# A change to a kernel

A Trainium2 kernel in Tile for eight cores. Each change is traced through the code before it is run; then its result is given, and at the end why.

## The reference

~~~python
import numpy as np
import jax
import jax.numpy as jnp
def _softmax(x, axis=-1):
    return jax.nn.softmax(x, axis=axis)
def _gelu(x):
    return jax.nn.gelu(x, approximate=True)
def _silu(x):
    return jax.nn.silu(x)
def _sigmoid(x):
    return jax.nn.sigmoid(x)
def _layernorm(x, axis=-1, eps=1e-5):
    m = jnp.mean(x, axis=axis, keepdims=True)
    v = jnp.var(x, axis=axis, keepdims=True)
    return (x - m) / jnp.sqrt(v + eps)
def _scatter_add(tgt, idx, src, axis=0):
    return tgt.at[idx].add(src)
def _segment_sum(src, seg, n):
    return jax.ops.segment_sum(src, seg, n)
kernel_name = 'mk_conv_seq_d1_conv_nchw512_5f3a53'
def setup_float32(seed: int = 0):
    np.random.seed(seed)
    _w = jnp.asarray
    def _rec_inputs():
        import jax
        import jax.numpy as jnp
        _gk = jax.random.key(0)
        x = 7.22e-05 + 1 * jax.random.normal(jax.random.fold_in(_gk, 1), (16, 512, 32, 32), jnp.float32)
        return x
    x = _rec_inputs()
    def _L0_conv_setup():
        import jax, jax.numpy as jnp
        import numpy as np
        import math
        GROUPS = 32
        EPS = 1e-05
        NUM_HEADS = 8
        def group_norm(x, gamma, beta):
            B, C, T = x.shape
            xg = x.reshape(B, GROUPS, C // GROUPS, T)
            mean = xg.mean(axis=(2, 3), keepdims=True)
            var = xg.var(axis=(2, 3), keepdims=True)
            xn = (xg - mean) * jax.lax.rsqrt(var + EPS)
            return xn.reshape(B, C, T) * gamma[None, :, None] + beta[None, :, None]
        def qkv_attention(qkv, num_heads):
            B, C3, T = qkv.shape
            split = C3 // (3 * num_heads)
            q, k, v = jnp.split(qkv, 3, axis=1)
            scale = 1.0 / math.sqrt(math.sqrt(split))
            q = (q * scale).reshape(B * num_heads, split, T)
            k = (k * scale).reshape(B * num_heads, split, T)
            v = v.reshape(B * num_heads, split, T)
            w = jnp.einsum('bct,bcs->bts', q, k)
            w = jax.nn.softmax(w.astype(jnp.float32), axis=-1).astype(w.dtype)
            out = jnp.einsum('bts,bcs->bct', w, v)
            return out.reshape(B, -1, T)
        key = jax.random.key(0)
        ks = jax.random.split(key, 6)
        B, C, H, W = (16, 512, 32, 32)
        x = jax.random.normal(ks[0], (B, C, H, W), dtype=jnp.float32)
        gamma = jnp.ones((C,), jnp.float32)
        beta = jnp.zeros((C,), jnp.float32)
        w_qkv = jax.random.normal(ks[1], (3 * C, C), jnp.float32) * (1.0 / math.sqrt(C))
        b_qkv = jax.random.normal(ks[2], (3 * C,), jnp.float32) * 0.01
        w_proj = jax.random.normal(ks[3], (C, C), jnp.float32) * (1.0 / math.sqrt(C))
        b_proj = jax.random.normal(ks[4], (C,), jnp.float32) * 0.01
        return {'x': x, 'gamma': gamma, 'beta': beta, 'w_qkv': w_qkv, 'b_qkv': b_qkv, 'w_proj': w_proj, 'b_proj': b_proj}
    _L0_conv_all = _L0_conv_setup()
    _L0_conv_in = {k: v for k, v in _L0_conv_all.items() if k in ('gamma', 'beta', 'w_qkv', 'b_qkv', 'w_proj', 'b_proj', )}
    del _L0_conv_all
    return {
        "x": x,
        "L0_conv_gamma": _L0_conv_in["gamma"],
        "L0_conv_beta": _L0_conv_in["beta"],
        "L0_conv_w_qkv": _L0_conv_in["w_qkv"],
        "L0_conv_b_qkv": _L0_conv_in["b_qkv"],
        "L0_conv_w_proj": _L0_conv_in["w_proj"],
        "L0_conv_b_proj": _L0_conv_in["b_proj"],
    }
def reference_float32(x, L0_conv_gamma, L0_conv_beta, L0_conv_w_qkv, L0_conv_b_qkv, L0_conv_w_proj, L0_conv_b_proj):
    import jax
    import jax.numpy as jnp
    def _L0_conv_ref(x, gamma, beta, w_qkv, b_qkv, w_proj, b_proj):
        import jax, jax.numpy as jnp
        import numpy as np
        import math
        GROUPS = 32
        EPS = 1e-05
        NUM_HEADS = 8
        def group_norm(x, gamma, beta):
            B, C, T = x.shape
            xg = x.reshape(B, GROUPS, C // GROUPS, T)
            mean = xg.mean(axis=(2, 3), keepdims=True)
            var = xg.var(axis=(2, 3), keepdims=True)
            xn = (xg - mean) * jax.lax.rsqrt(var + EPS)
            return xn.reshape(B, C, T) * gamma[None, :, None] + beta[None, :, None]
        def qkv_attention(qkv, num_heads):
            B, C3, T = qkv.shape
            split = C3 // (3 * num_heads)
            q, k, v = jnp.split(qkv, 3, axis=1)
            scale = 1.0 / math.sqrt(math.sqrt(split))
            q = (q * scale).reshape(B * num_heads, split, T)
            k = (k * scale).reshape(B * num_heads, split, T)
            v = v.reshape(B * num_heads, split, T)
            w = jnp.einsum('bct,bcs->bts', q, k)
            w = jax.nn.softmax(w.astype(jnp.float32), axis=-1).astype(w.dtype)
            out = jnp.einsum('bts,bcs->bct', w, v)
            return out.reshape(B, -1, T)
        b, c = (x.shape[0], x.shape[1])
        spatial = x.shape[2:]
        xf = x.reshape(b, c, -1)
        xn = group_norm(xf, gamma, beta)
        qkv = jnp.einsum('oc,bct->bot', w_qkv, xn) + b_qkv[None, :, None]
        h = qkv_attention(qkv, NUM_HEADS)
        h = jnp.einsum('oc,bct->bot', w_proj, h) + b_proj[None, :, None]
        return (xn + h).reshape(b, c, *spatial)
    def _gn(v, G=32, eps=1e-5):
        B_, C_, H_, W_ = v.shape
        g = v.reshape(B_, G, C_ // G, H_, W_)
        m = jnp.mean(g, axis=(2, 3, 4), keepdims=True)
        s = jnp.var(g, axis=(2, 3, 4), keepdims=True)
        return ((g - m) / jnp.sqrt(s + eps)).reshape(v.shape)
    def _ln_c(v, eps=1e-6):
        m = jnp.mean(v, axis=1, keepdims=True)
        s = jnp.var(v, axis=1, keepdims=True)
        return (v - m) / jnp.sqrt(s + eps)
    def _ln_t(v, eps=1e-5):
        m = jnp.mean(v, axis=-1, keepdims=True)
        s = jnp.var(v, axis=-1, keepdims=True)
        return (v - m) / jnp.sqrt(s + eps)
    def _to_tokens(v):
        B_, C_, H_, W_ = v.shape
        return v.reshape(B_, C_, H_ * W_).transpose(0, 2, 1)
    def _from_tokens(t, like):
        B_, C_, H_, W_ = like.shape
        return t.transpose(0, 2, 1).reshape(B_, C_, H_, W_)
    x = _L0_conv_ref(x, L0_conv_gamma, L0_conv_beta, L0_conv_w_qkv, L0_conv_b_qkv, L0_conv_w_proj, L0_conv_b_proj)
    return x
_drawn_inputs = setup_float32
def setup_float32(seed=0):
    import zlib
    import numpy as np
    out = dict(_drawn_inputs(seed))
    spreads = {'L0_conv_gamma': (1.0, 0.2), 'L0_conv_beta': (0.0, 0.1)}
    factors = {'L0_conv_b_qkv': 5.983, 'L0_conv_b_proj': 6.11}
    for name, (base, spread) in spreads.items():
        noise = np.random.default_rng([zlib.crc32(name.encode()), seed]).standard_normal(out[name].shape)
        drawn = base * np.exp(spread * noise) if base else spread * noise
        out[name] = jnp.asarray(drawn.astype(out[name].dtype))
    for name, factor in factors.items():
        out[name] = (out[name] * factor).astype(out[name].dtype)
    return out
def setup_inputs():
    return {k: jnp.asarray(v).astype(jnp.bfloat16) for k, v in setup_float32(0).items()}
def reference(**inputs):
    out = reference_float32(**{k: v.astype(jnp.float32) for k, v in inputs.items()})
    return jax.tree.map(lambda v: v.astype(jnp.bfloat16), out)
~~~

## The kernel

This version passes the check below.

~~~python
import concourse.bass as bass
from concourse import mybir
from concourse.libnrt import (
    PhysicalAddress,
    get_dma_mask_from_physical,
    logical_to_physical_core_id,
)
F32 = mybir.dt.float32
BF = mybir.dt.bfloat16
AF = mybir.ActivationFunctionType
ALU = mybir.AluOpType
ENG = mybir.EngineType
NCORES = 8
EPS = 1e-5
SAFE = 512.0
def input_shard_spec():
    return {}
def _rank0_route(arm):
    me = arm.logical % NCORES
    p0 = logical_to_physical_core_id(arm.logical - me, arm.node_id_4)
    return me, p0, PhysicalAddress.from_phys(p0).pnc
def _arrivals(arm, p0):
    total = 0
    for r in range(1, NCORES):
        src = logical_to_physical_core_id(arm.logical + r, arm.node_id_4)
        total += bin(get_dma_mask_from_physical(src, p0)).count("1")
    return total
def kernel(tc, ins, outs):
    nc = tc.nc
    x = ins["x"]
    gamma, beta = ins["L0_conv_gamma"], ins["L0_conv_beta"]
    w_qkv, b_qkv = ins["L0_conv_w_qkv"], ins["L0_conv_b_qkv"]
    w_proj, b_proj = ins["L0_conv_w_proj"], ins["L0_conv_b_proj"]
    out = outs[0]
    xv = x[:, :, :, :].rearrange("b (ct p) h w -> b ct p (h w)", p=128)
    outv = out[:, :, :, :].rearrange("(r b) c h w -> b r c (h w)", b=2)
    recv = [nc.dram_tensor(f"recv_{i}", [8, 128, no, 512], BF) for i, no in enumerate((4, 4, 2, 2))]
    with (
        tc.sbuf_pool(name="cst", bufs=1) as cst,
        tc.sbuf_pool(name="work", bufs=2) as work,
        tc.psum_pool(name="ps", bufs=2) as ps,
    ):
        recv += [cst.tile([128, 8, 1026], BF, name="recv4")]
        recv += [cst.tile([128, 8, 256], BF, name=f"recv{i}") for i in range(5, 9)]
        coll = tc.collective(
            replica_groups=[list(range(NCORES))],
            shared_outs=[r[:] for r in recv],
            sems=9,
        )
        body(tc, nc, x, out, coll, cst, work, ps, xv, outv, gamma, beta, w_qkv, b_qkv,
             w_proj, b_proj, recv)
def body(tc, nc, x, out, coll, cst, work, ps, xv, outv, gamma, beta, w_qkv, b_qkv,
         w_proj, b_proj, recv):
    ident = cst.tile([128, 128], BF, name="ident")
    nc.gpsimd.memset(ident[:], 0.0)
    nc.gpsimd.affine_select(
        out=ident[:], in_=ident[:], compare_op=ALU.not_equal, fill=1.0, base=0,
        pattern=[[-1, 128]], channel_multiplier=1)
    gmat = cst.tile([128, 8, 16], F32, name="gmat")
    nc.gpsimd.memset(gmat[:], 1.0 / 16.0)
    nc.gpsimd.affine_select(
        out=gmat[:], in_=gmat[:], compare_op=ALU.is_ge, fill=0.0, base=0,
        pattern=[[-16, 8], [0, 16]], channel_multiplier=1)
    nc.gpsimd.affine_select(
        out=gmat[:], in_=gmat[:], compare_op=ALU.is_ge, fill=0.0, base=15,
        pattern=[[16, 8], [0, 16]], channel_multiplier=-1)
    xn = [cst.tile([128, 4, 1024], BF, name=f"xn{b}") for b in range(2)]
    prow = cst.tile([24, 128], BF, name="prow")
    par = cst.tile([128, 24], F32, name="par")
    parb = cst.tile([128, 24], BF, name="parb")
    wT = cst.tile([128, 4, 1536], BF, name="wT")
    wpT = cst.tile([128, 4, 512], BF, name="wpT")
    nhalf = cst.tile([128, 4], F32, name="nhalf")
    nc.gpsimd.memset(nhalf[:], -0.5)
    pids = {e: e.partition_id() for e in (nc.sync, nc.scalar)}
    def load_x(b, ct, eng):
        eng.dma_start(out=xn[b][:, ct, :],
                      in_=xv[bass.ds(pids[eng] * 2 + b, 1), ct, :, :].rearrange("o p f -> (o p) f"))
    load_x(0, 0, nc.sync)
    load_x(0, 1, nc.scalar)
    load_x(0, 2, nc.sync)
    load_x(0, 3, nc.scalar)
    for o in (512, 0, 1024):
        nc.sync.dma_start_transpose(out=wT[:, :, o:o + 512], in_=w_qkv[o:o + 512, :])
    nc.gpsimd.dma_start(out=prow[0:4, :], in_=gamma[:].rearrange("(k p) -> k p", p=128))
    nc.gpsimd.dma_start(out=prow[4:8, :], in_=beta[:].rearrange("(k p) -> k p", p=128))
    nc.gpsimd.dma_start(out=prow[8:20, :], in_=b_qkv[:].rearrange("(k p) -> k p", p=128))
    nc.gpsimd.dma_start(out=prow[20:24, :], in_=b_proj[:].rearrange("(k p) -> k p", p=128))
    for ct in range(4):
        load_x(1, ct, nc.sync)
    nc.sync.dma_start_transpose(out=wpT[:], in_=w_proj[:, :])
    vT = [cst.tile([128, 8, 8, 65], BF, name=f"vT{b}") for b in range(2)]
    for b in range(2):
        nc.gpsimd.memset(vT[b][:, :, :, 64:65], 1.0)
    def mm_tile(shape=(128, 512), dt=F32):
        return ps.tile(list(shape), dt, name="f", bufs=2)
    scr = cst.tile([128, 1024], BF, name="scr")
    gst = [dict(
        st=cst.tile([128, 4, 2, 6], F32, name=f"bnst{b}"),
        mv=cst.tile([128, 4, 2], F32, name=f"mv{b}"),
        sq=cst.tile([128, 4], F32, name=f"sq{b}"),
        sa=cst.tile([128, 4], F32, name=f"sa{b}"),
        sb=cst.tile([128, 4], F32, name=f"sb{b}"),
    ) for b in range(2)]
    def gn_aggr(b, ct):
        t = gst[b]
        nc.vector.bn_aggr(t["mv"][:, ct, :], t["st"][:, ct, :, :].rearrange("p a b -> p (a b)"))
    def gn_stats(b, ct, halves=(0, 1), agg=True):
        for h in halves:
            nc.vector.bn_stats(gst[b]["st"][:, ct, h, :], xn[b][:, ct, h * 512:(h + 1) * 512])
        if agg and 1 in halves:
            gn_aggr(b, ct)
    def gn_sq(b, *sls):
        t = gst[b]
        for sl in sls:
            nc.vector.tensor_tensor(t["sq"][:, sl], t["mv"][:, sl, 0], t["mv"][:, sl, 0], ALU.mult)
        for sl in sls:
            nc.vector.tensor_tensor(t["mv"][:, sl, 1], t["mv"][:, sl, 1], t["sq"][:, sl], ALU.add)
    def gn_stats_act(b, ct, m):
        nc.scalar.activation(scr[:], xn[b][:, ct, :], (AF.Identity, AF.Square)[m],
                             scale=(1.0 / 1024, 1.0 / 32)[m], accum_out=gst[b]["mv"][:, ct, m:m + 1])
    def gn_coef(b):
        t = gst[b]
        mv, sq, sa, sb = t["mv"], t["sq"], t["sa"], t["sb"]
        gp = ps.tile([128, 4, 2], F32, name="f", bufs=2)
        nc.tensor.matmul(gp[:].rearrange("p a b -> p (a b)"), gmat[:].rearrange("p a b -> p (a b)"),
                         mv[:].rearrange("p a b -> p (a b)"), start=True, stop=True)
        nc.scalar.activation(sq[:], gp[:, :, 0], AF.Square)
        nc.vector.scalar_tensor_tensor(sa[:], gp[:, :, 1], EPS, sq[:], ALU.add, ALU.subtract)
        nc.vector.tensor_copy(sb[:], gp[:, :, 0])
        nc.gpsimd.tensor_tensor(sa[:], sa[:], nhalf[:], ALU.pow)
    def gn_coef2(b):
        t = gst[b]
        sa, sb = t["sa"], t["sb"]
        nc.vector.tensor_tensor(sb[:], sb[:], par[:, 0:4], ALU.mult)
        nc.vector.tensor_tensor(sb[:], sb[:], sa[:], ALU.mult)
        nc.vector.tensor_tensor(sa[:], sa[:], par[:, 0:4], ALU.mult)
        nc.vector.tensor_tensor(sb[:], par[:, 4:8], sb[:], ALU.subtract)
    def gn_apply(eng, b, ct, sl):
        t = gst[b]
        v = xn[b][:, ct, sl]
        if eng is nc.scalar:
            eng.activation(v, v, AF.Identity, scale=t["sa"][:, ct:ct + 1], bias=t["sb"][:, ct:ct + 1])
        else:
            eng.tensor_scalar(v, v, t["sa"][:, ct:ct + 1], t["sb"][:, ct:ct + 1], ALU.mult, ALU.add)
    q_t = {(b, p): None for b in range(2) for p in range(4)}
    k_t = dict(q_t)
    I16 = mybir.dt.int16
    kmx, qab = {}, {}
    def qk_mm(b, p, which, half):
        ot = which * 4 + p
        pt = mm_tile()
        for i, ct in enumerate((0, 1, 3, 2)):
            nc.tensor.matmul(pt[:], wT[:, ct, ot * 128:(ot + 1) * 128],
                             xn[b][:, ct, half * 512:(half + 1) * 512], start=i == 0, stop=i == 3)
        return pt
    def qk_out(pt, b, p, which, half, act=False):
        d = (q_t, k_t)[which]
        if d[b, p] is None:
            d[b, p] = work.tile([128, 1024], BF, name=f"{'qk'[which]}{p}", bufs=1)
        o = d[b, p][:, half * 512:(half + 1) * 512]
        bias = par[:, 8 + which * 4 + p:][:, 0:1]
        if act:
            nc.scalar.activation(o, pt[:], AF.Identity, bias=bias)
        else:
            nc.vector.tensor_scalar(o, pt[:], bias, None, ALU.add)
    def qk_chunk(b, p, which, half, act=False):
        qk_out(qk_mm(b, p, which, half), b, p, which, half, act)
    def kmax(b, p, half, eng=nc.gpsimd):
        if half == 0:
            kmx[b, p] = (work.tile([128, 2], F32, name="km", bufs=8), work.tile([128, 4], BF, name="kmm", bufs=8))
        m, mm = kmx[b, p]
        nc.vector.tensor_reduce(m[:, half:half + 1], k_t[b, p][:, half * 512:(half + 1) * 512],
                                mybir.AxisListType.X, ALU.max, apply_absolute_value=True)
        if half == 0:
            eng.tensor_scalar(mm[:, 0:2], hmask[:], m[:, 0:1], 1.0, ALU.mult, ALU.mult)
        else:
            eng.tensor_scalar(mm[:, 2:4], hmask[:], m[:, 1:2], 1.0, ALU.mult, ALU.mult)
    def qabs(b, p, half):
        qab[b, p, half] = work.tile([128, 512], BF, name="qab", bufs=6)
        nc.vector.tensor_scalar(qab[b, p, half][:].bitcast(I16),
                                q_t[b, p][:, half * 512:(half + 1) * 512].bitcast(I16), 0x7FFF, None,
                                ALU.bitwise_and)
    def ck_item(b, p, half):
        i = 8 * b + 2 * p + half
        bp = ps.tile([128, 4, 4], F32, name="f", bufs=2)
        for s in range(4):
            nc.tensor.matmul(bp[:, s, :], qab[b, p, half][:, s * 128:(s + 1) * 128], kmx[b, p][1][:],
                             start=True, stop=True)
        mx = work.tile([128, 1], F32, name="mxb", bufs=3)
        nc.vector.tensor_reduce(mx[:], bp[:].rearrange("p a b -> p (a b)"), mybir.AxisListType.X, ALU.max)
        nc.vector.tensor_scalar(sc[:, i:i + 1], mx[:], SAFE, 0.125, ALU.is_le, ALU.mult)
        q = q_t[b, p][:, half * 512:(half + 1) * 512]
        nc.vector.tensor_scalar(q, q, sc[:, i:i + 1], None, ALU.mult)
    def chunk(b, p, which, half):
        qk_chunk(b, p, which, half)
        (kmax if which else qabs)(b, p, half)
    def flag_item():
        nc.vector.tensor_reduce(stage_t[3][:, 1024:1025], sc[:], mybir.AxisListType.X, ALU.min)
        nc.vector.tensor_scalar(stage_t[3][:, 1024:1025], stage_t[3][:, 1024:1025], 0.1, None, ALU.is_ge)
    def v_chunk(b, tt):
        pt = mm_tile()
        for ct in range(4):
            nc.tensor.matmul(pt[:], xn[b][:, ct, tt * 128:(tt + 1) * 128],
                             wT[:, ct, 1024:1536], start=ct == 0, stop=ct == 3)
        nc.vector.tensor_copy(vT[b][:, tt, :, 0:64], pt[:].rearrange("p (h d) -> p h d", h=8))
    blocks = [(0, 0, 512), (0, 512, 512), (1, 0, 512), (1, 512, 256), (1, 768, 256)]
    units = [(k, p) for k in range(5) for p in range(4)]
    steps, first, last = [], [], []
    for u, (k, p) in enumerate(units):
        first.append(len(steps))
        steps += [(u, i) for i in range(8 if blocks[k][2] == 512 else 4)]
        last.append(len(steps) - 1)
    pT, hsb, hT = {}, {}, {}
    stage_t = [cst.tile([128, 4 * w + 2 * (k == 3)], BF, name=f"stage{k}") for k, (_, _, w) in enumerate(blocks)]
    stage = [t[:, 0:4 * w].rearrange("p (o t) -> p o t", o=4) for t, (_, _, w) in zip(stage_t, blocks)]
    nc.gpsimd.memset(stage_t[3][:, 1024:1026], 1.0)
    nc.gpsimd.memset(recv[4][:, :, 1024:1026], 1.0)
    ones = cst.tile([128, 1], F32, name="ones")
    nc.gpsimd.memset(ones[:], 1.0)
    sc = cst.tile([128, 16], F32, name="sc")
    hmask = cst.tile([128, 2], F32, name="hmask")
    nc.gpsimd.memset(hmask[:], 0.0)
    nc.gpsimd.memset(hmask[0:64, 0:1], 1.0)
    nc.gpsimd.memset(hmask[64:128, 1:2], 1.0)
    bpc = cst.tile([128, 4], F32, name="bpc")
    def ptv(u):
        w = blocks[units[u][0]][2]
        return pT[u][:].rearrange("p (s h t) -> p s h t", s=8, h=2)if w == 512 else \
            pT[u][:, 0:4096].rearrange("p (s h t) -> p s h t", s=8, h=2)
    def qk_step(u, i, sp=None):
        k, p = units[u]
        b, t0, w = blocks[k]
        n = 512 // w
        if i == 0:
            pT[u] = work.tile([128, 8192], BF, name="pT", bufs=3)
        if sp is None:
            sp = ps.tile([128, 2, 512], F32, name="s", bufs=3)
        for j in range(n):
            s = i * n + j
            for h in range(2):
                nc.tensor.matmul(sp[:, h, j * w:(j + 1) * w],
                                 k_t[b, p][64 * h:64 * h + 64, s * 128:(s + 1) * 128],
                                 q_t[b, p][64 * h:64 * h + 64, t0:t0 + w],
                                 start=True, stop=True)
        return lambda: nc.scalar.activation(
            ptv(u)[:, i * n:(i + 1) * n, :, :],
            sp[:].rearrange("p h (j t) -> p j h t", j=n), AF.Exp)
    def av_mm(pt, u, a, h, tt, s, start, stop):
        k, p = units[u]
        nc.tensor.matmul(pt[:, a, h, :], ptv(u)[:, s, h, tt * 128:(tt + 1) * 128],
                         vT[blocks[k][0]][:, s, 2 * p + h, :], start=start, stop=stop)
    def av_norm(pt, u, t2):
        rc = work.tile([128, 2, 2], F32, name="rc", bufs=4)
        nc.vector.reciprocal(rc[:], pt[:, :, :, 64])
        nc.vector.tensor_tensor(hsb[u][:, 2 * t2:2 * t2 + 2, :, :], pt[:, :, :, 0:64],
                                rc[:].unsqueeze(3).to_broadcast([128, 2, 2, 64]), ALU.mult)
    def av_tile(u, t2):
        if t2 == 0:
            hsb[u] = work.tile([128, 4, 2, 64], BF, name="hsb", bufs=3)
        return ps.tile([128, 2, 2, 65], F32, name="f", bufs=2)
    def av_item(u, t2):
        pt = av_tile(u, t2)
        for a in range(2):
            for h in range(2):
                for s in range(8):
                    av_mm(pt, u, a, h, 2 * t2 + a, s, s == 0, s == 7)
        av_norm(pt, u, t2)
    def tr_item(u):
        k, p = units[u]
        n = blocks[k][2] // 128
        pt = mm_tile((128, n, 128), BF)
        for tt in range(n):
            nc.tensor.transpose(pt[:, tt, :], hsb[u][:, tt, :, :].rearrange("p a b -> p (a b)"), ident[:])
        if k not in hT:
            hT[k] = work.tile([128, 4, 512], BF, name="hT", bufs=2)
        nc.vector.tensor_copy(hT[k][:, p, 0:n * 128], pt[:].rearrange("p a b -> p (a b)"))
    def proj_mm(pt, k, ot, p, **kw):
        nc.tensor.matmul(pt, wpT[:, p, ot * 128:(ot + 1) * 128], hT[k][:, p, 0:blocks[k][2]], **kw)
    def proj_chunk(k, ot):
        b, t0, w = blocks[k]
        pt = mm_tile((128, w))
        for p in range(4):
            proj_mm(pt[:], k, ot, p, start=p == 0, stop=p == 3)
        nc.vector.scalar_tensor_tensor(stage[k][:, ot, :], pt[:], bpc[:, ot:ot + 1],
                                       xn[b][:, ot, t0:t0 + w], ALU.add, ALU.add)
    def bias_item():
        pt = mm_tile((128, 4))
        for ot in range(4):
            for p in range(4):
                nc.tensor.matmul(pt[:, ot:ot + 1], wpT[:, p, ot * 128:(ot + 1) * 128],
                                 parb[:, 16 + p:17 + p], start=p == 0, stop=p == 3)
        nc.vector.tensor_tensor(bpc[:], pt[:], par[:, 20:24], ALU.add)
    pieces = [(0, 0, 4), (1, 0, 4), (2, 0, 2), (2, 2, 2), (3, 0, 4)] + [(4, ot, 1) for ot in range(4)]
    def send(piece):
        k, o0, no = pieces[piece]
        b, t0, w = blocks[k]
        own = stage[k][:, o0:o0 + no, :]
        src = stage_t[3][:] if k == 3 else stage[k][:, o0, :] if k == 4 else own
        ov = outv[b]
        buf = recv[piece]
        sem = cc.sems[piece]
        for arm in tc.SwitchCoreId([ENG.Pool, ENG.SP]):
            me, p0, pnc = _rank0_route(arm)
            if me:
                cc.remote_dma(buf[me] if k < 3 else buf[:, me, :], src, remote_sem=sem, pid=pnc,
                              routing_id=arm.pa.rid,
                              dma_engine_mask=get_dma_mask_from_physical(arm.pa.phys, p0))
            else:
                if piece == 0:
                    cc.wait_entry_barrier(synchronizes=[r[:] for r in recv])
                nc.sync.dma_start(
                    out=ov[0, o0 * 128:(o0 + no) * 128, t0:t0 + w].rearrange("(o p) t -> p o t", p=128),
                    in_=own)
                cc.wait_inc(sem, _arrivals(arm, p0), acquire=[buf[:]])
                for i in range(no):
                    o = ov[1:8, (o0 + i) * 128:(o0 + i + 1) * 128, t0:t0 + w]
                    if k < 3:
                        nc.sync.dma_start(out=o, in_=buf[1:8, :, i, :])
                    else:
                        nc.sync.dma_start(out=o.rearrange("r p t -> p r t"), in_=buf[:, 1:8, i * w:(i + 1) * w])
    def exact():
        ov = out[:, :, :, :].rearrange("b (ot p) h w -> b p ot (h w)", p=128)
        with tc.For_i(0, 2 * NCORES, 1) as bb:
            for ct in range(4):
                nc.sync.dma_start(out=xn[0][:, ct, :],
                                  in_=xv[bass.ds(bb, 1), ct, :, :].rearrange("o p f -> (o p) f"))
            for ct in range(4):
                gn_stats(0, ct)
            gn_sq(0, slice(0, 4))
            gn_coef(0)
            gn_coef2(0)
            for ct in range(4):
                gn_apply(nc.vector, 0, ct, slice(0, 1024))
            for d in (q_t, k_t):
                for p in range(4):
                    d[0, p] = None
            for p in range(4):
                for which in range(2):
                    for half in range(2):
                        qk_chunk(0, p, which, half)
            for tt in range(8):
                v_chunk(0, tt)
            for tb in range(2):
                ht = work.tile([128, 4, 512], BF, name="hT", bufs=2)
                for p in range(4):
                    hs = work.tile([128, 4, 2, 64], BF, name="hsb", bufs=3)
                    for tt in range(4):
                        for h in range(2):
                            rows = slice(64 * h, 64 * h + 64)
                            t0 = tb * 512 + tt * 128
                            sp = ps.tile([128, 1024], F32, name="s", bufs=3)
                            for j in range(2):
                                nc.tensor.matmul(sp[:, j * 512:(j + 1) * 512], q_t[0, p][rows, t0:t0 + 128],
                                                 k_t[0, p][rows, j * 512:(j + 1) * 512], start=True, stop=True)
                            mx = work.tile([128, 2], F32, name="mx", bufs=2)
                            nc.vector.tensor_reduce(mx[:, 0:1], sp[:], mybir.AxisListType.X, ALU.max)
                            nc.vector.tensor_scalar(mx[:, 1:2], mx[:, 0:1], -0.125, None, ALU.mult)
                            pe = work.tile([128, 8, 128], BF, name="pe", bufs=2)
                            nc.scalar.activation(pe[:].rearrange("p s f -> p (s f)"), sp[:], AF.Exp,
                                                 scale=0.125, bias=mx[:, 1:2])
                            tq = ps.tile([128, 8, 128], BF, name="f", bufs=2)
                            for s in range(8):
                                nc.tensor.transpose(tq[:, s, :], pe[:, s, :], ident[:])
                            pt = work.tile([128, 8, 128], BF, name="pt", bufs=2)
                            nc.vector.tensor_copy(pt[:], tq[:])
                            o = ps.tile([128, 65], F32, name="f", bufs=2)
                            for s in range(8):
                                nc.tensor.matmul(o[:], pt[:, s, :], vT[0][:, s, 2 * p + h, :],
                                                 start=s == 0, stop=s == 7)
                            rc = work.tile([128, 1], F32, name="rx", bufs=2)
                            nc.vector.reciprocal(rc[:], o[:, 64:65])
                            nc.vector.tensor_scalar(hs[:, tt, h, :], o[:, 0:64], rc[:], None, ALU.mult)
                    tq = mm_tile((128, 4, 128), BF)
                    for tt in range(4):
                        nc.tensor.transpose(tq[:, tt, :], hs[:, tt, :, :].rearrange("p a b -> p (a b)"), ident[:])
                    nc.vector.tensor_copy(ht[:, p, :], tq[:].rearrange("p a b -> p (a b)"))
                for ot in range(4):
                    pt = mm_tile()
                    for p in range(4):
                        nc.tensor.matmul(pt[:], wpT[:, p, ot * 128:(ot + 1) * 128], ht[:, p, :],
                                         start=p == 0, stop=p == 3)
                    nc.vector.scalar_tensor_tensor(stage[tb][:, ot, :], pt[:], bpc[:, ot:ot + 1],
                                                   xn[0][:, ot, tb * 512:(tb + 1) * 512], ALU.add, ALU.add)
                nc.sync.dma_start(
                    out=ov[bass.ds(bb, 1), :, :, tb * 512:(tb + 1) * 512].rearrange("o p c t -> (o p) c t"),
                    in_=stage[tb][:])
    items, byname = [], {}
    def item(name, cost, dve, fn, *args, ready=0, dl=126, preds=(), exp=None, post=0):
        it = dict(name=name, cost=cost, dve=dve, run=lambda: fn(*args), ready=ready, dl=dl,
                  preds=[byname[q] for q in preds if q in byname], exp=exp, post=post, done=None)
        items.append(it)
        byname[name] = it
    MM = 1052
    def qk_items(b, p, ready=0, preds=()):
        for w, h in ((1, 0), (1, 1), (0, 0), (0, 1)):
            u = 8 * b + p + 4 * (w == 0 and h == 1)
            item(("qk", b, p, w, h), MM, 660, chunk, b, p, w, h, dl=first[u] - 4, ready=ready, preds=preds,
                 post=(330, 730)[w])
            if w == 0:
                item(("ck", b, p, h), 120, 270, ck_item, b, p, h, dl=first[u] - 1, post=400,
                     preds=[("qk", b, p, 0, h), ("qk", b, p, 1, 0), ("qk", b, p, 1, 1)])
    for tt in range(8):
        item(("v", 0, tt), MM, 600, v_chunk, 0, tt)
    for p in range(4):
        qk_items(0, p)
    for ct in (2, 3):
        for h in range(2):
            item(("st", ct, h), 0, 650, gn_stats, 1, ct, (h,), ready=8 + 8 * (ct - 2) + 4 * h)
    item("sq", 0, 80, gn_sq, 1, slice(2, 4), preds=[("st", ct, h) for ct in (2, 3) for h in range(2)])
    for ct in range(2):
        for m in range(2):
            item(("sta", ct, m), 0, 0, gn_stats_act, 1, ct, m, ready=6 + 6 * ct + 3 * m)
    item("coef", 430, 500, gn_coef, 1, preds=["sq"] + [("sta", ct, m) for ct in range(2) for m in range(2)], dl=24)
    item("coef2", 0, 300, gn_coef2, 1, preds=["coef"])
    for ct in range(4):
        item(("ap", ct), 0, 0, gn_apply, nc.gpsimd, 1, ct, slice(0, 1024), preds=["coef2"])
    aps = [("ap", ct) for ct in range(4)]
    for tt in range(8):
        item(("v", 1, tt), MM, 600, v_chunk, 1, tt, preds=aps, ready=36)
    for p in range(4):
        qk_items(1, p, last[4 + p] + 1, aps)
    item("flag", 0, 200, flag_item, preds=[("ck", b, p, h) for b in range(2) for p in range(4) for h in range(2)], dl=112)
    item("bias", 300, 100, bias_item, ready=20, dl=40)
    nlast = len(units) - 1
    for u, (k, p) in enumerate(units[:-1]):
        n = blocks[k][2] // 256
        b = blocks[k][0]
        lim = first[u + 3] if u + 3 <= nlast else 124 if u + 3 == nlast + 1 else 999
        if p == 3:
            pd = {0: 56, 1: 80, 3: last[15] + 6}.get(k, last[u] + 12)
            lim = min(lim, last[u] + (6 if k > 1 else 8))
        for t2 in range(n):
            item(("av", u, t2), 1060, 450, av_item, u, t2, exp=last[u], dl=lim,
                 preds=[("v", b, tt) for tt in range(8)])
        item(("tr", u), 66 * 2 * n, 165 * n, tr_item, u, preds=[("av", u, t2) for t2 in range(n)],
             dl=lim + (1 if p == 3 else 2))
        if p == 3:
            for ot in range(4):
                item(("pj", k, ot), MM * n // 2, 330 * n, proj_chunk, k, ot,
                     preds=["bias"] + [("tr", u - q) for q in range(4)], dl=pd + ot)
            for i, (kk, o0, no) in enumerate(pieces):
                if kk == k:
                    item(("send", i), 0, 0, send, i, preds=[("pj", k, o0 + j) for j in range(no)] + ["flag"] * (k == 3),
                         dl=pd + o0 + no)
    for it in reversed(items):
        for q in it["preds"]:
            q["dl"] = min(q["dl"], it["dl"] - 1)
    junk = cst.tile([128, 512], BF, name="junk")
    def warm(n):
        jp = ps.tile([128, 512], F32, name="s", bufs=3)
        for _ in range(n):
            nc.tensor.matmul(jp[:], junk[:, 0:128], junk[:], start=True, stop=True)
    ck = dict(pe=0.0, act=0.0, dve=0.0, f=0)
    fbank, sbank, expd = [0.0, 0.0], [0.0, 0.0, 0.0], {}
    def emit(it):
        for q in it["preds"]:
            if q["done"] is None:
                emit(q)
        it["run"]()
        items.remove(it)
        if it["name"][0] == "sta":
            ck["act"] = max(ck["act"], ck["pe"]) + 1050
        if it["cost"] == 0:
            ck["dve"] = max(ck["dve"], ck["pe"]) + it["dve"] if it["dve"] else ck["dve"]
        else:
            i = ck["f"]
            ck["f"] ^= 1
            ck["pe"] = max(ck["pe"], fbank[i], max([q["done"] for q in it["preds"]], default=0)) + it["cost"]
            ck["dve"] = max(ck["dve"], ck["pe"] + 200) + it["dve"]
            fbank[i] = ck["dve"] + 60
        ck["dve"] += it["post"]
        it["done"] = max(ck["dve"] + 60, ck["pe"] + {"ap": 9000, "qk": 0, "coef": 1800, "sta": 3000}.get(
            it["name"] if isinstance(it["name"], str) else it["name"][0], 0))
    def emit_steps(g, n):
        ex = []
        ck["pe"] += 109
        for j in range(n):
            k, p = units[steps[g + j][0]]
            ck["pe"] = max(ck["pe"], sbank[(g + j) % 3],
                           byname["ck", blocks[k][0], p, blocks[k][1] // 512]["done"] or 0) + 263
            ck["act"] = max(ck["act"], ck["pe"] + 200) + 910
            sbank[(g + j) % 3] = ck["act"] + 60
            expd[g + j] = ck["act"] + 60
            ex.append(qk_step(*steps[g + j]))
        ck["pe"] += 109
        for e in ex:
            e()
    def BURST(g):
        return 3 if g < 112 else 2
    def ok(it, g):
        return it["ready"] <= g and all(q["done"] is not None and q["done"] <= ck["pe"] for q in it["preds"]) \
            and (it["exp"] is None or expd.get(it["exp"], 1e18) <= ck["pe"])
    def rate(g):
        best, c = 0.0, 0.0
        for it in sorted(items, key=lambda it: it["dl"]):
            if it["dl"] < 200:
                c += it["cost"]
                best = max(best, c / max(1, it["dl"] - g))
        return best
    cc = None
    with tc.manual_schedule(engines={ENG.PE, ENG.Activation, ENG.DVE}):
        nc.vector.memset(junk[:], 0.0)
        nc.vector.memset(gst[0]["sq"][:], 0.0)
        nc.scalar.activation(scr[:, 0:1], junk[:, 0:1], AF.Exp)
        warm(23)
        gn_stats_act(0, 2, 0)
        gn_stats_act(0, 2, 1)
        for ct in (0, 1, 3):
            gn_stats(0, ct, agg=False)
        for ct in (0, 1, 3):
            gn_aggr(0, ct)
        gn_sq(0, slice(0, 2), slice(3, 4))
        gn_coef(0)
        pp = ps.tile([128, 24], BF, name="s", bufs=3)
        nc.tensor.transpose(pp[:], prow[:], ident[0:24, 0:24])
        nc.vector.tensor_copy(par[:], pp[:])
        gn_coef2(0)
        warm(10)
        for h, ct, e in ((0, 0, nc.vector), (0, 3, nc.scalar), (0, 1, nc.vector), (0, 2, nc.vector),
                         (1, 3, nc.scalar), (1, 0, nc.vector), (1, 2, nc.scalar), (1, 1, nc.vector)):
            gn_apply(e, 0, ct, slice(h * 512, h * 512 + 512))
        nc.vector.tensor_copy(parb[:], par[:])
        qk_chunk(0, 0, 1, 0, act=True)
        kmax(0, 0, 0, nc.vector)
        qk_chunk(0, 0, 1, 1, act=True)
        qk_chunk(0, 0, 0, 0, act=True)
        kmax(0, 0, 1, nc.vector)
        qabs(0, 0, 0)
        pt = qk_mm(0, 1, 1, 0)
        ck_item(0, 0, 0)
        qk_out(pt, 0, 1, 1, 0)
        kmax(0, 1, 0)
        chunk(0, 1, 1, 1)
        ck.update(dve=2500.0)
        fbank[:] = 700.0, 2200.0
        for n in (("qk", 0, 0, 1, 0), ("qk", 0, 0, 1, 1), ("qk", 0, 0, 0, 0), ("ck", 0, 0, 0),
                  ("qk", 0, 1, 1, 0), ("qk", 0, 1, 1, 1)):
            items.remove(byname[n])
            byname[n]["done"] = 0.0 if n[1:3] == (0, 0) else 2600.0
        emit_steps(0, 3)
        emit(byname["qk", 0, 1, 0, 0])
        emit(byname["v", 0, 0])
        with coll as cc:
            g, carry, end = 3, 0.0, first[nlast]
            while g < end:
                n = min(BURST(g), end - g)
                quota = carry + n * rate(g)
                emit_steps(g, n)
                g += n
                for it in sorted(items, key=lambda it: it["dl"]):
                    if it["done"] is None and it["dl"] < g:
                        quota -= it["cost"]
                        emit(it)
                while True:
                    c = [it for it in items if ok(it, g)]
                    if not c:
                        break
                    it = min(c, key=lambda it: (it["cost"] > 0, it["dl"]))
                    wait = max([sbank[(g + j) % 3] - ck["pe"] - 372 * j for j in range(BURST(g))])
                    fw = fbank[ck["f"]] - ck["pe"] if it["cost"] else 0
                    if it["cost"] and (it["cost"] / 2 > quota and wait < 150 or
                                       fw > 200 and wait < fw and it["dl"] > g + 1):
                        break
                    quota -= it["cost"]
                    emit(it)
                carry = min(max(quota, -1000), 1000)
            k, u = 4, nlast
            b, t0, w = blocks[k]
            acc = [None, None]
            def acc_mm(e, p):
                if p == 0:
                    acc[e] = ps.tile([128, 2, 256], F32, name="s", bufs=3)
                for j in range(2):
                    if p == 0:
                        nc.tensor.matmul(acc[e][:, j, :], ident[:], xn[b][:, 2 * e + j, t0:t0 + w],
                                         start=j == 0, stop=False)
                    proj_mm(acc[e][:, j, :], k, 2 * e + j, p, start=False, stop=p == 3 and j == 1)
            def av_last(pt, ss):
                for s in ss:
                    for a in range(2):
                        for h in range(2):
                            av_mm(pt, u, a, h, a, s, s + a + h == 0, s + a + h == 9)
            for i in range(2):
                qk_step(u, i)()
            rest = sorted([it for it in items if it["name"] != ("av", u - 1, 0) and it["name"] != ("tr", u - 1)],
                          key=lambda it: it["dl"])
            for it in rest:
                if it["done"] is None:
                    emit(it)
            qk_step(u, 2)()
            qk_step(u, 3)()
            emit(byname["av", u - 1, 0])
            for p in range(2):
                acc_mm(0, p)
            pt = av_tile(u, 0)
            av_last(pt, range(4))
            for p in range(2):
                acc_mm(1, p)
            emit(byname["tr", u - 1])
            av_last(pt, range(4, 8))
            for e in range(2):
                acc_mm(e, 2)
            av_norm(pt, u, 0)
            tr_item(u)
            for e in range(2):
                acc_mm(e, 3)
            for j in range(2):
                nc.vector.tensor_scalar(stage[k][:, j, :], acc[0][:, j, :], bpc[:, j:j + 1], None, ALU.add)
                nc.scalar.activation(stage[k][:, j + 2, :], acc[1][:, j, :], AF.Identity,
                                     bias=bpc[:, j + 2:j + 3])
            for ot in (0, 2, 1, 3):
                send(5 + ot)
            cnt = cst.tile([128, 1], F32, name="cnt")
            tot = cst.tile([1, 1], mybir.dt.int32, name="tot")
            nc.vector.tensor_reduce(cnt[:], recv[4][:, :, 1024], mybir.AxisListType.X, ALU.add)
            nc.vector.tensor_tensor(cnt[:], cnt[:], stage_t[3][:, 1024:1025], ALU.add)
            tp = ps.tile([1, 1], F32, name="f", bufs=2)
            nc.tensor.matmul(tp[:], cnt[:], ones[:], start=True, stop=True)
            nc.vector.tensor_copy(tot[:], tp[:])
    safe = nc.values_load(tot[0:1, 0:1], min_val=0, max_val=9 * 128,
                          skip_runtime_bounds_check_because="a sum of 9 * 128 zeros and ones")
    with tc.If(safe < 9 * 128):
        exact()
~~~

## The check

Each version is built for the chip and then run in the instruction-level simulator with its race detector on. The run must end, and the outputs must be finite and agree with the reference within bounds. A version can fail by a data race, a semaphore race, a deadlock, NaN or inf, wrong values, a read of memory that it has not written, or a refusal by the build. The simulator fills memory that was never written with NaN and refuses most reads of bytes that still belong to an earlier tile. Tile gives a tile its slot at its first write; tiles of one tag take their slots in the order in which the code first writes them, while other ready work may be reordered; a deadlock over slots is found when the kernel is built. The race detector takes semaphore waits and drains, with what follows from them, as order. Queue order serves between TensorE's matmuls and transposes, except in the row-tile case below; on another engine it does not order a compute instruction's write after an earlier compute instruction's read, whatever the distance. It also counts as data races, when nothing orders them, two engines on one PSUM bank and 32-partition quadrant, reads included; two matmuls from different row tiles of one tiling mode into one bank and quadrant; and two Pool instructions in which different Q7 cores both read or both write the same 16 partitions, the cores being counted from each operand's start partition. A wait on an engine's compute instruction covers its earlier compute instructions. Most reads of SBUF or PSUM bytes last written under another tensor's name are refused, padding included.

## Change 1, to the kernel above

~~~diff
--- before.py
+++ after.py
@@ -125,9 +125,14 @@
         gp = ps.tile([128, 4, 2], F32, name="f", bufs=2)
         nc.tensor.matmul(gp[:].rearrange("p a b -> p (a b)"), gmat[:].rearrange("p a b -> p (a b)"),
                          mv[:].rearrange("p a b -> p (a b)"), start=True, stop=True)
-        nc.scalar.activation(sq[:], gp[:, :, 0], AF.Square)
+        if b == 0:
+            nc.scalar.activation(sq[:], gp[:, :, 0], AF.Square)
+        else:
+            nc.vector.tensor_copy(sb[:], gp[:, :, 0])
+            nc.vector.tensor_tensor(sq[:], sb[:], sb[:], ALU.mult)
         nc.vector.scalar_tensor_tensor(sa[:], gp[:, :, 1], EPS, sq[:], ALU.add, ALU.subtract)
-        nc.vector.tensor_copy(sb[:], gp[:, :, 0])
+        if b == 0:
+            nc.vector.tensor_copy(sb[:], gp[:, :, 0])
         nc.gpsimd.tensor_tensor(sa[:], sa[:], nhalf[:], ALU.pow)
     def gn_coef2(b):
         t = gst[b]
@@ -181,14 +186,15 @@
         nc.vector.tensor_scalar(qab[b, p, half][:].bitcast(I16),
                                 q_t[b, p][:, half * 512:(half + 1) * 512].bitcast(I16), 0x7FFF, None,
                                 ALU.bitwise_and)
-    def ck_item(b, p, half):
+    def ck_item(b, p, half, bp=None):
         i = 8 * b + 2 * p + half
-        bp = ps.tile([128, 4, 4], F32, name="f", bufs=2)
+        if bp is None:
+            bp = ps.tile([128, 16], F32, name="f", bufs=2)[:]
         for s in range(4):
-            nc.tensor.matmul(bp[:, s, :], qab[b, p, half][:, s * 128:(s + 1) * 128], kmx[b, p][1][:],
+            nc.tensor.matmul(bp[:, 4 * s:4 * s + 4], qab[b, p, half][:, s * 128:(s + 1) * 128], kmx[b, p][1][:],
                              start=True, stop=True)
         mx = work.tile([128, 1], F32, name="mxb", bufs=3)
-        nc.vector.tensor_reduce(mx[:], bp[:].rearrange("p a b -> p (a b)"), mybir.AxisListType.X, ALU.max)
+        nc.vector.tensor_reduce(mx[:], bp, mybir.AxisListType.X, ALU.max)
         nc.vector.tensor_scalar(sc[:, i:i + 1], mx[:], SAFE, 0.125, ALU.is_le, ALU.mult)
         q = q_t[b, p][:, half * 512:(half + 1) * 512]
         nc.vector.tensor_scalar(q, q, sc[:, i:i + 1], None, ALU.mult)
@@ -258,9 +264,12 @@
     def av_tile(u, t2):
         if t2 == 0:
             hsb[u] = work.tile([128, 4, 2, 64], BF, name="hsb", bufs=3)
-        return ps.tile([128, 2, 2, 65], F32, name="f", bufs=2)
-    def av_item(u, t2):
-        pt = av_tile(u, t2)
+        f = ps.tile([128, 276], F32, name="f", bufs=2)
+        return f[:, 0:260].rearrange("p (a h d) -> p a h d", a=2, h=2), f[:, 260:276]
+    def av_item(u, t2, ck=None):
+        pt, bp = av_tile(u, t2)
+        if ck is not None:
+            ck_item(*ck, bp)
         for a in range(2):
             for h in range(2):
                 for s in range(8):
@@ -457,7 +466,17 @@
         for q in it["preds"]:
             if q["done"] is None:
                 emit(q)
-        it["run"]()
+        fused = None
+        if it["name"][0] == "av":
+            fused = min([q for q in items if q["name"][0] == "ck" and ok(q, 999)], key=lambda q: q["dl"], default=None)
+        if fused is None:
+            it["run"]()
+        else:
+            av_item(*it["name"][1:], fused["name"][1:])
+            items.remove(fused)
+            ck["pe"] = max(ck["pe"], fbank[ck["f"]]) + fused["cost"]
+            ck["dve"] = max(ck["dve"], ck["pe"] + 200) + fused["dve"] + fused["post"]
+            fused["done"] = ck["dve"] + 60
         items.remove(it)
         if it["name"][0] == "sta":
             ck["act"] = max(ck["act"], ck["pe"]) + 1050
@@ -487,7 +506,7 @@
         for e in ex:
             e()
     def BURST(g):
-        return 3 if g < 112 else 2
+        return 2 if sbank[(g + 2) % 3] - ck["pe"] - 2 * 372 > 100 else 3
     def ok(it, g):
         return it["ready"] <= g and all(q["done"] is not None and q["done"] <= ck["pe"] for q in it["preds"]) \
             and (it["exp"] is None or expd.get(it["exp"], 1e18) <= ck["pe"])
@@ -553,18 +572,18 @@
                         quota -= it["cost"]
                         emit(it)
                 while True:
-                    c = [it for it in items if ok(it, g)]
+                    c = [it for it in items if ok(it, g) and (it["name"][0] != "ck" or it["dl"] <= g + 5)]
                     if not c:
                         break
                     it = min(c, key=lambda it: (it["cost"] > 0, it["dl"]))
                     wait = max([sbank[(g + j) % 3] - ck["pe"] - 372 * j for j in range(BURST(g))])
                     fw = fbank[ck["f"]] - ck["pe"] if it["cost"] else 0
-                    if it["cost"] and (it["cost"] / 2 > quota and wait < 150 or
+                    if it["cost"] and (it["cost"] / 2 > quota + wait or
                                        fw > 200 and wait < fw and it["dl"] > g + 1):
                         break
                     quota -= it["cost"]
                     emit(it)
-                carry = min(max(quota, -1000), 1000)
+                carry = min(max(quota, -500), 500)
             k, u = 4, nlast
             b, t0, w = blocks[k]
             acc = [None, None]
@@ -593,7 +612,7 @@
             emit(byname["av", u - 1, 0])
             for p in range(2):
                 acc_mm(0, p)
-            pt = av_tile(u, 0)
+            pt, _ = av_tile(u, 0)
             av_last(pt, range(4))
             for p in range(2):
                 acc_mm(1, p)
~~~

### Trace

1. Hunks in order.
 (a) `gn_coef`: for b=1 the ACT Square of `gp` becomes a DVE copy into `sb` and a DVE multiply into `sq`.
 (b) `ck_item` takes an optional `bp`, now 16 flat columns under PSUM tag `f`.
 (c) `av_tile` makes one `[128, 276]` fp32 tile and returns two views. `av_item` may run a ck first in columns 260:276.
 (d) `emit` fuses a ready ck into an "av" item.
 (e) `BURST` depends on `sbank`.
 (f) The main loop filters ck by `dl <= g + 5`, uses `quota + wait`, and clips carry to 500.
 (g) The tail unpacks `pt, _`.

2. (a) Is `sq` or `sb` read unwritten? For b=1, `nc.vector.tensor_copy(sb[:], gp[:, :, 0])` writes all four columns, then `tensor_tensor(sq[:], sb[:], sb[:], ALU.mult)` writes all of `sq`. Both precede the `scalar_tensor_tensor`, which has one PSUM tensor input and one SBUF tensor input. The Trainium skill's PSUM page allows VectorE one PSUM tensor input. The same-engine read after write needs a wait, and Tile inserts waits from tracked accesses. The value is still var = E[x²] + EPS − mean². b=0 and `exact()` keep the old order.

3. (b, c) Shapes: 276·4 = 1104 bytes, under one 2 KiB bank. `f[:, 0:260]` splits as 2·2·65 = 260. ck writes `bp[:, 4*s:4*s+4]`, s=0 → 0:4, s=3 → 12:16, all 16 columns, and the reduce reads those 16. `av_norm` reads `pt[:, :, :, 64]` on the view, which is legal. The tag keeps 2 slots, so PSUM is 2 + 3·2 = 8 banks as before.

4. (c) Do accumulation flags clash in the shared bank? The four ck matmuls are closed single groups. Each AV group (a,h) then starts with `s == 0`, clearing the bank's bits, and finishes before the next opens. Only bits are cleared, not data, so a finished group and the ck columns keep their values.

5. (c) Is there a bank conflict: DVE reduces 260:276 while PE begins AV in 0:260 of that bank? The columns are disjoint, so an address-only tracker would miss it. The PSUM page warns that disjoint columns still collide. Both views belong to the single tile `f`, and Tile serialises any same-bank pair of two engines within a tensor, so the first AV matmul waits for the reduce. Can that wait close a cycle? The reduce depends on ck matmuls earlier on PE and on earlier DVE work only. It cannot.

6. (d) Bookkeeping. `fused["name"][1:]` is (b,p,half) and `it["name"][1:]` is (u,t2). The parameter `ck` shadows the dict only inside `av_item`. Can a fused item be emitted twice? It is removed and gets `done`, and every loop tests `done is None`. ck preds are qk items, which lead to aps and coefs and never to av, so no outer frame can be emitting the same ck. String names index to a letter and match neither "av" nor "ck".

7. (d) Does an early ck harm q? The multiply is in place on one half of `q_t[b, p]`, after `qabs` through the preds. Steps reading the other half touch different columns. b=1 reuses tag `q{p}` only from `ready = last[4+p]+1`, after every b=0 read is issued.

8. (f) Does delaying ck exhaust `qab` (bufs=6)? A seventh q chunk written before the first ck could deadlock. Before any av, the deadlines are q chunks p=1 (4), p=2 (12), p=3 (20), v 23, av 24, then (0,0,0,1) at 28. Cks of the first three carry dl 7, 15, 23, and the filter admits them five steps ahead. After that each av takes one ck. The chunks (1,p,0,1) at 92..104 are the densest, with the avs of units 9 to 11 among them, so a backlog of about four is the estimate. `km` and `kmm` have 8 slots for 8 (b,p) pairs.

9. (e, f) Main question: can a burst contain step first[u] while its ck is not emitted? The forced pass fires only at `dl < g`, with dl = first[u]−1, so a three-step burst starting at first[u]−2 would read unscaled q. By hand: after the prologue pe=1007; qk(0,1,0,0) gives pe 2059, done 3550; v gives pe 3252. Steps 3 to 5 give pe 4259, g=6. ck(0,1,0), dl 7: preds 3550 and 2600 are below 4259, `wait` = max(535, 1073), so it is emitted before step 8.

10. Next unit: qk(0,2,1,0) ends at pe 5431 and qk(0,2,1,1) at 6483; then `wait` is −613 and the loop breaks. Steps 6 to 8 run, pe 7490, g=9. qk(0,2,0,0) is emitted with done 10111, another qk follows, and steps 9 to 11 bring pe to 10601 at g=12. ck(0,2,0), dl 15, passes 15 <= 17 and 10111 <= 10601, and goes out ahead of step 16.

11. Middle and late trips. Negative `wait` now withholds work: after a burst about two 1052-cost items go out unless quota exceeds roughly 3100. But `rate` is c/(dl−g), which grows as a deadline nears and restores the quota. `fw` cannot block an item with `dl <= g + 1`. Second-half q chunks have long slack and are scaled by avs long before. This margin is estimated, not run trip by trip.

12. av(u) becomes ready after last[u], with limit first[u+3] (sooner for p == 3), about 16 steps later for full units and 8 for short ones. Unit 16 has limit 124 = `end`, and is not forced at g=124, so only eager emission between 116 and 124 can place it before the tail's `qk_step(u, 0)`. Few items remain there, and the rate rises towards 124. This is the tightest slot place. In a three-step burst at g ≥ 112 each of the three `s` slots has its previous exp already issued.

13. (g) `av_last` and `av_norm` get the 4-D view; columns 260:276 stay unread. Sends keep their deadline order, with piece 0 first. `flag` still requires all sixteen cks.

14. Weighing: no certain fault appears. The riskiest new access is the DVE reduce in a bank that AV matmuls then write, closed by both views being cut from `f = ps.tile([128, 276], ...)`. The remaining doubt is emission order: a ck missing its first step (wrong values) or an av missing a `pT` slot (deadlock). The forecast is a pass.

Verdict before the run: it passes the check (chance of passing: 73 in 100).

### Result

The version gave wrong values.

~~~text
AssertionError: relative error 2.038635e-01 > 2e-2
assert 0.20386351580876244 < 0.02
~~~

## Trying a fix

The relative error 2.038635e-01 against 2e-2 says finite but wrong values. The gap is the one step 9 asked about. A ck has `dl=first[u] - 1`, and the forced pass tests `it["dl"] < g`, so it forces the ck only at g = first[u]. A three-step burst from first[u]-2 or first[u]-1 issues step first[u] before `ck_item` multiplies q by 0.125, and its scores are eight times too large. Eager emission used to cover this. Now `it["cost"] / 2 > quota + wait` breaks the loop when `wait` is negative, also at a 1052-cost item sorted ahead, and likely leaves some ck unissued. A repair must force each ck at g = first[u]-2 whatever the clocks say. Its deadline covers both loops; loosening the break would only hide the gap.

~~~diff
--- before.py
+++ after.py
@@ -408,5 +408,5 @@
                  post=(330, 730)[w])
             if w == 0:
-                item(("ck", b, p, h), 120, 270, ck_item, b, p, h, dl=first[u] - 1, post=400,
+                item(("ck", b, p, h), 120, 270, ck_item, b, p, h, dl=first[u] - 3, post=400,
                      preds=[("qk", b, p, 0, h), ("qk", b, p, 1, 0), ("qk", b, p, 1, 1)])
     for tt in range(8):
~~~

With first[u]-3 the forced pass takes the ck by g = first[u]-2, and a burst from first[u]-3 ends at first[u]-1, so no step reads unscaled q. The q chunks keep first[u]-4, since the back-propagation gives the same number. No tile or bank is added, and `qab` slots free no later by deadline. The modelled clocks shift, so the `pT` slot of unit 16 near step 124 stays the main risk, with a second hidden fault behind it. Chance of passing: 77 in 100.

The patched version passed the check.

The pass confirms that an unforced ck was the fault; which unit was late was not shown, and the patched version was not run on a chip. The patch cures it; eager choice gives up two steps of delay. "only at g = first[u]" is false: `it["dl"] < g` holds later too, at first[u]+1 or first[u]+2 after those bursts. "must force each ck at g = first[u]-2" is too strong: `emit_steps` could emit it.

## Why change 1 failed

Program order defines the data flow, and Tile orders an early read before the later in-place multiply. So the code must emit the ck before the first step that reads its half. Eager emission, not a deadline, protected the passing kernel; `["done"] or 0` accepts a missing ck. `sc` comes from `qab` and `kmx`, so the flag stays good and `exact()` is not chosen. A chip would give the same wrong sums.

The trace in hindsight. Step 9 asked the right question and step 11 closed it without evidence: "This margin is estimated, not run trip by trip." Only the early trips around units 1 and 2 were computed. Their numbers recount, with one exception in step 10: it left out the zero-cost item `("sta", 0, 0)`, which goes out at g=6 and raises `ck["act"]` from 6554 to 7604. With `sbank[2]` = 10394 the `wait` before the next qk is then 56, so qk(0,3,1,1) goes out too, and pe at g=12 is 11840, not 10601; the conclusion that 10111 lies below pe still holds.

Growth of `rate` was then taken as a guarantee, and the printed code offers none. `ok` also demands `q["done"] <= ck["pe"]` for the ck's three predecessors.

Step 9 also drew the window too narrowly. A burst starting at `first[u] - 1` has `dl` equal to `g`, which is not forced either, and even a two-step burst then reaches the unit's first step. The patched version's deadline closes both starts.

Step 6 has a harmless slip: the eager `while True` loop does not test `done is None`. It is safe because it draws afresh from `items`, from which a fused ck has been removed.

Step 11's note that `fw` cannot block at `dl <= g + 1` is true but leaves the quota test. Step 14 did name the fault, "a ck missing its first step (wrong values)", yet forecast a pass.

To carry over. When a change to a build-time scheduler delays an item that rewrites an operand in place, check that something forces it out before every reader, at each possible burst start, because Tile keeps whatever order the code emits for those conflicting accesses.
